# A change to a kernel

A Trainium2 kernel in Tile for eight cores. Each change is traced through the code before it is run; then its result is given, and at the end why.

## The inputs

From the reference program:

~~~python
kernel_name = 'mk_seq_preln_d1_jaxref_r8_9670b2'
~~~

The reference program's inputs, by name, type and shape, before any split over the cores:

~~~text
L0_attn_x: bfloat16 [16, 256, 128]
L0_attn_Wq: bfloat16 [128, 128]
L0_attn_Wk: bfloat16 [128, 128]
L0_attn_Wv: bfloat16 [128, 128]
L0_attn_Wo: bfloat16 [128, 128]
L0_ffn_Wqkv: bfloat16 [6, 128, 3072]
L0_ffn_q_scale: bfloat16 [6, 64]
L0_ffn_k_scale: bfloat16 [6, 64]
L0_ffn_Wo: bfloat16 [6, 1024, 128]
L0_ffn_ln_g: bfloat16 [6, 128]
L0_ffn_ln_b: bfloat16 [6, 128]
L0_ffn_W1: bfloat16 [6, 128, 682]
L0_ffn_b1: bfloat16 [6, 682]
L0_ffn_W2: bfloat16 [6, 341, 128]
L0_ffn_b2: bfloat16 [6, 128]
~~~

## The kernel

This version passes the check below.

~~~python
import contextlib
import math
import ml_dtypes
import numpy as np
from concourse import bass, mybir
from concourse.alu_op_type import AluOpType as Alu
F32 = mybir.dt.float32
BF = mybir.dt.bfloat16
Act = mybir.ActivationFunctionType
AX = mybir.AxisListType
DEPTH = 6
NEG = -1.0e30
def input_shard_spec():
    return {"L0_attn_x": (("core_a", "core_b", "hbm"), None, None)}
def _consts():
    cols = {}
    parts = []
    def add(name, arr):
        a = np.zeros((128, arr.shape[1]), np.float32)
        a[: arr.shape[0]] = arr
        o = sum(p.shape[1] for p in parts)
        cols[name] = (o, arr.shape[1])
        parts.append(a)
    add("ident", np.eye(128))
    add("ones", np.full((128, 128), 1.0 / 128))
    add("center", np.eye(128) - 1.0 / 128)
    p = np.arange(128)
    add("tri", np.where(p[None, :] > p[:, None], NEG, 0))
    E4 = np.zeros((128, 2, 32))
    for which in range(2):
        for half in range(2):
            E4[half * 64:(half + 1) * 64, which, 2 * half + which] = 1
    add("E", E4.reshape(128, 64))
    pm = np.zeros((128, 128))
    pm[p, p ^ 32] = 1
    add("perm", pm)
    m = np.zeros((128, 2, 4, 2, 32), np.float32)
    a = p % 32
    b = np.arange(32)
    m[:, :, :, 0, :] = np.where(b[None, :] < a[:, None], NEG, 0)[:, None, None]
    m[:, :, :, 1, :] = np.where(b[None, :] > a[:, None], NEG, 0)[:, None, None]
    m[:32, 0, :, 0, :] = NEG
    add("lmask", m.reshape(128, 512))
    return np.concatenate(parts, 1).astype(ml_dtypes.bfloat16), cols
def _rope():
    half = np.arange(0, 64, 2, dtype=np.float64)
    inv = 1.0 / 10000.0 ** (half / 64)
    t = np.arange(256, dtype=np.float64)
    fr = t[:, None] * inv[None, :]
    base = (half + 0.4 * 64) / (1.4 * 64)
    power = (t - 128) / 16
    sc = base[None, :] ** power[:, None]
    cos, sin = np.cos(fr), np.sin(fr)
    out = np.zeros((128, 4, 256), np.float32)
    for which in range(2):
        s = sc if which == 0 else 1.0 / sc
        C = np.concatenate([cos * s, cos * s], 1).T
        S = np.concatenate([sin * s, -sin * s], 1).T
        out[:64, 2 * which] = C
        out[64:, 2 * which] = C
        out[:64, 2 * which + 1] = S
        out[64:, 2 * which + 1] = S
    kb = np.full((128, 1), 0.5 * math.log(LNS), np.float32)
    for c in range(4):
        kb[[32 * c, 32 * c + 2]] += math.log(8.0)
    cap = np.full((128, 1), 1e12, np.float32)
    for c in range(4):
        cap[[32 * c, 32 * c + 2]] *= 8.0
    tiny = np.full((128, 1), LNS * 1e-33, np.float32)
    return np.concatenate([out.reshape(128, 1024), kb, cap, tiny], 1).astype(np.float32)
def kernel(tc, ins, outs):
    with contextlib.ExitStack() as es:
        _Kernel(tc, ins, outs, es).run()
CH = [(0, 128), (128, 256), (341, 469), (469, 597), (256, 341), (597, 682)]
LNS = 65536.0
class _Kernel:
    def __init__(self, tc, ins, outs, es):
        self.tc, self.nc, self.ins, self.out = tc, tc.nc, ins, outs[0]
        self.cst = es.enter_context(tc.sbuf_pool(name="cst", bufs=1))
        self.wp = es.enter_context(tc.sbuf_pool(name="wp", bufs=2))
        self.dr = es.enter_context(tc.tile_pool(name="dr", bufs=2, space=bass.MemoryType.DRAM))
        self.ps = es.enter_context(tc.psum_pool(name="ps", bufs=3))
        self.wk = es.enter_context(tc.sbuf_pool(name="wk", bufs=2))
        self.W = {}
        self.cur = 0
        self.last_tab = None
        self.at = [(-1, 0), (-1, 0)]
        self.ready = 0
    def bank(self, tag, name, dt=F32):
        bufs = BANKS[tag]
        return self.ps.tile([128, 512 if dt == F32 else 1024], dt, name="%s_%d" % (name, self.cur), tag="ps_" + tag, bufs=bufs)
    def tab_op(self, ins):
        if self.last_tab is not None:
            self.tc.add_manual_dep(ins.ins, self.last_tab.ins.name, mybir.DependencyInfo(
                mybir.DependencyClass.NoSync, mybir.DependencyReason.DATA), reason="table order")
        self.last_tab = ins
        return ins
    def act(self, *a, **k):
        return self.tab_op(self.nc.scalar.activation(*a, **k))
    def C(self, name, rows=128):
        o, n = self.cc[name]
        return self.cb[:rows, o:o + n]
    def eng(self, e):
        return {"v": self.nc.vector, "p": self.nc.gpsimd, "s": self.nc.scalar}[e]
    def copy(self, e, dst, src):
        if e == "s":
            self.nc.scalar.copy(dst, src)
        else:
            self.eng(e).tensor_copy(dst, src)
    def queue(self, e):
        return {"y": self.nc.sync, "p": self.nc.gpsimd, "s": self.nc.scalar}[e]
    def pc(self, i, l):
        return self.pcol[:, i, l:l + 1]
    def setup(self):
        nc, ins, cst = self.nc, self.ins, self.cst
        cb_np, self.cc = _consts()
        cdram = nc.inline_tensor(cb_np, name="cbf")
        rdram = nc.inline_tensor(_rope(), name="rope")
        self.tab_op(nc.scalar.preload_act_table_set("natural_log_exp_and_others"))
        self.xrow = cst.tile([128, 2, 2, 128], BF, name="xrow")
        self.cb = cst.tile([128, cb_np.shape[1]], BF, name="cb")
        self.w0 = cst.tile([128, 4, 128], BF, name="w0")
        nc.sync.dma_start(self.xrow[:, 0], ins["L0_attn_x"][0, :, :].rearrange("(p i) d -> p i d", i=2))
        nc.scalar.dma_start(self.cb[:, 0:512], cdram[:, 0:512])
        for i, n in enumerate(["Wq", "Wk", "Wv", "Wo"]):
            (nc.sync if i % 2 else nc.scalar).dma_start(self.w0[:, i, :], ins["L0_attn_" + n][:, :])
        nc.sync.dma_start(self.xrow[:, 1], ins["L0_attn_x"][1, :, :].rearrange("(p i) d -> p i d", i=2))
        nc.sync.dma_start(self.cb[:, 512:], cdram[:, 512:])
        prow = cst.tile([6, 64 + 64 + 128 + 128 + 682 + 128], BF, name="prow")
        off = 0
        poff = {}
        for key, src, n in (("qs", "L0_ffn_q_scale", 64), ("ks", "L0_ffn_k_scale", 64), ("g", "L0_ffn_ln_g", 128),
                            ("b", "L0_ffn_ln_b", 128), ("b1", "L0_ffn_b1", 682), ("b2", "L0_ffn_b2", 128)):
            poff[key] = off
            nc.gpsimd.dma_start(prow[:, off:off + n], ins[src][:, :])
            off += n
        self.prow, self.poff = prow, poff
        rope = cst.tile([128, 1027], F32, name="rope")
        self.rope = rope[:, 0:1024].rearrange("p (a b c) -> p a b c", a=2, b=2)
        self.kb = rope[:, 1024:1027]
        self.load_layer(0)
        nc.sync.dma_start(rope[:], rdram[:, :])
        self.load_layer(1)
        self.epsb = cst.tile([128, 1], F32, name="epsb")
        nc.vector.memset(self.epsb[:], 1e-5)
        self.xs = {}
        for b in range(2):
            for k in range(2):
                t = cst.tile([128, 256], BF, name="xs%d%d" % (b, k))
                nc.vector.memset(t[64:128, 0:1], 0.0)
                self.xs[b, k] = t
        self.x1 = [cst.tile([128, 256], F32, name="x1_%d" % b) for b in range(2)]
        self.sres = [cst.tile([128, 256], F32, name="sres%d" % b) for b in range(2)]
        self.mine = [cst.tile([128, 256], BF, name="mine%d" % b) for b in range(2)]
        self.w0T = cst.tile([128, 4, 128], BF, name="w0T")
        self.w0p = cst.tile([128, 2, 16, 32], BF, name="w0p")
        nc.vector.memset(self.w0p[:], 0.0)
    def params(self):
        nc = self.nc
        pst = self.bank("s", "pst")
        self.pcol = self.cst.tile([128, 11, 6], F32, name="pcol")
        self.lnb = self.cst.tile([128, 6], BF, name="lnb")
        specs = [(i, h, k, 0, 64) for i, k in enumerate(("qs", "ks")) for h in (0, 64)]
        specs += [(2, 0, "g", 0, 128), (3, 0, "b", 0, 128), (4, 0, "b2", 0, 128)]
        specs += [(5 + i, 0, "b1", a, b) for i, (a, b) in enumerate(CH)]
        for i, o, k, a, b in specs:
            nc.tensor.matmul(pst[o:o + b - a, i * 6:i * 6 + 6], self.prow[:, self.poff[k] + a:self.poff[k] + b],
                             self.ident[:6, :6], start=True, stop=True)
        nc.vector.tensor_copy(self.pcol[:, 0:9, :], pst[:, 0:54].rearrange("p (a b) -> p a b", b=6))
        nc.vector.tensor_copy(self.pcol[:85, 9:11, :], pst[:85, 54:66].rearrange("p (a b) -> p a b", b=6))
        nc.vector.tensor_copy(self.lnb[:], self.pcol[:, 3, :])
    def load_layer(self, l):
        if l >= DEPTH:
            return
        nc, wp, ins = self.nc, self.wp, self.ins
        q = self.queue(PLACE["wq"] if l > 1 else "y")
        w = {}
        w["qkv"] = wp.tile([128, 3072], BF, name="qkv")
        q.dma_start(w["qkv"][:], ins["L0_ffn_Wqkv"][l, :, :])
        w["o"] = wp.tile([128, 8, 128], BF, name="wo")
        src = ins["L0_ffn_Wo"][l, :, :].rearrange("(g j d) n -> j d g n", g=4, j=4)
        for j in range(4):
            half, k = j // 2, j % 2
            q.dma_start(w["o"][half * 64:half * 64 + 64, k * 4:k * 4 + 4, :], src[j])
        w["1"] = wp.tile([128, 682], BF, name="w1")
        q.dma_start(w["1"][:], ins["L0_ffn_W1"][l, :, :])
        w["2"] = wp.tile([128, 3, 128], BF, name="w2")
        q.dma_start(w["2"][:, 0:2, :], ins["L0_ffn_W2"][l, 0:256, :].rearrange("(c p) n -> p c n", p=128))
        q.dma_start(w["2"][:85, 2, :], ins["L0_ffn_W2"][l, 256:341, :])
        self.W[l] = w
    def prep_layer(self, l, eng):
        if l >= DEPTH:
            return
        self.ready = l + 1
        nc, wp, w = self.nc, self.wp, self.W[l]
        w["tab"] = wp.tile([128, 2, 2, 256], BF, name="tab", bufs=2)
        for i in (1, 0):
            eng.tensor_scalar(w["tab"][:, i], self.rope[:, i], self.pc(i, l), None, Alu.mult)
        w["1g"] = wp.tile([128, 682], BF, name="w1g", bufs=2)
        eng.tensor_scalar(w["1g"][:], w["1"][:], self.pc(2, l), None, Alu.mult)
        pb = self.bank("s", "pb")
        for i, (a, b) in enumerate(CH):
            nc.tensor.matmul(pb[:b - a, i:i + 1], w["1"][:, a:b], self.lnb[:, l:l + 1], start=True, stop=True)
        w["bias"] = wp.tile([128, 6], F32, name="bias")
        nc.vector.tensor_tensor(w["bias"][:, 0:4], pb[:, 0:4], self.pcol[:, 5:9, l], Alu.add)
        nc.vector.tensor_tensor(w["bias"][:85, 4:6], pb[:85, 4:6], self.pcol[:85, 9:11, l], Alu.add)
    def ahead(self):
        n = len(self.W)
        if n < DEPTH and min(self.at) >= (n - 2, len(STEPS) - 1) and self.at[0] >= (n - 1, AHEAD[0]):
            self.load_layer(n)
        n = self.ready
        if 2 <= n < len(self.W) and self.at[0] >= (n - 1, AHEAD[1]):
            self.prep_layer(n, self.eng(PLACE["prep"][2]))
    def layernorm(self, b, src_b, src_sub, out_dt):
        nc, wk = self.nc, self.wk
        pm = self.bank(TAG["pm"], "pm")
        if out_dt == BF:
            nc.tensor.matmul(pm[:, 0:256], self.center, src_b, start=True, stop=True)
            xc = pm[:, 0:256]
        else:
            nc.tensor.matmul(pm[:, 0:256], self.ones, src_b, start=True, stop=True)
            xc = wk.tile([128, 256], out_dt, name="xc%d" % b, bufs=1)
            nc.vector.tensor_tensor(xc[:], src_sub, pm[:, 0:256], Alu.subtract)
        sq = wk.tile([128, 256], BF, name="lnsq%d" % b)
        if out_dt == BF or PLACE["lnsq"][0] == "s":
            nc.scalar.activation(sq[:], xc[:], Act.Square)
        else:
            nc.vector.tensor_tensor(sq[:], xc[:], xc[:], Alu.mult)
        nc.tensor.matmul(pm[:, 256:512], self.ones, sq[:], start=True, stop=True)
        ve = wk.tile([128, 256], F32, name="ve%d" % b, bufs=1)
        self.act(ve[:], pm[:, 256:512], Act.Ln, bias=self.epsb[:])
        rs = wk.tile([128, 256], out_dt, name="rs%s%d" % ("f" if out_dt == F32 else "b", b), bufs=1)
        self.act(rs[:], ve[:], Act.Exp, scale=-0.5)
        return xc, rs
    def shift(self, b, k):
        nc, xs, s = self.nc, self.xs[b, k], self.sres[b]
        self.copy(PLACE["shift"][2 * k], xs[0:64, :], s[0:64, :])
        self.copy(PLACE["shift"][2 * k + 1], xs[64:128, 1:256], s[64:128, 0:255])
        return xs
    def w0_prep(self):
        nc = self.nc
        pw = self.bank("s", "pw", BF)
        for i in range(4):
            nc.tensor.transpose(pw[:, i * 128:(i + 1) * 128], self.w0[:, i, :], self.ident)
        nc.vector.tensor_copy(self.w0T[:], pw[:, 0:512].rearrange("p (a b) -> p a b", a=4))
        nc.vector.tensor_copy(self.w0p[:, :, :, 0:8], self.w0T[:, 0:2, :].rearrange("p a (h d) -> p a h d", d=8))
    def first(self, b):
        nc, wk, ident = self.nc, self.wk, self.ident
        pxt = self.bank("s", "pxt", BF)
        for i in range(2):
            nc.tensor.transpose(pxt[:, i * 128:(i + 1) * 128], self.xrow[:, b, i, :], ident)
        x0 = wk.tile([128, 256], F32, name="x0_%d" % b, bufs=1)
        xb0 = wk.tile([128, 256], BF, name="xb0_%d" % b, bufs=1)
        pv_ = pxt[:, 0:256].rearrange("p (i q) -> p q i", i=2)
        nc.vector.tensor_copy(xb0[:].rearrange("p (q i) -> p q i", i=2), pv_)
        nc.scalar.copy(x0[:].rearrange("p (q i) -> p q i", i=2), pv_)
        yield 1.0
        xc, rs = self.layernorm(b, xb0[:], x0[:], BF)
        xn = wk.tile([128, 256], BF, name="xn0_%d" % b, bufs=1)
        nc.vector.tensor_tensor(xn[:], xc[:], rs[:], Alu.mult)
        yield 1.5
        if b == 0:
            self.w0_prep()
        qkT = wk.tile([128, 2, 4, 256], BF, name="qkT%d" % b, bufs=1, tag="kt%d" % b)
        for g2 in range(2):
            for which in range(2):
                pq = self.bank(TAG["pq"], "pq")
                for k in range(2):
                    g = g2 * 2 + k
                    nc.tensor.matmul(pq[:, k * 256:(k + 1) * 256],
                                     self.w0p[:, which, 4 * g:4 * g + 4, :].rearrange("p a b -> p (a b)"), xn[:],
                                     start=True, stop=True)
                dst = qkT[:, which, 2 * g2:2 * g2 + 2, :].rearrange("p a b -> p (a b)")
                f = 1.0 if which else 1.0 / math.sqrt(8.0)
                if PLACE["qk0"][2 * g2 + which] == "s":
                    nc.scalar.activation(dst, pq[:], Act.Copy, scale=f)
                else:
                    nc.vector.tensor_scalar(dst, pq[:], f, None, Alu.mult)
            yield L0["proj"]
        v9 = wk.tile([128, 2, 16, 9], BF, name="v9_%d" % b, bufs=1)
        nc.gpsimd.memset(v9[:], 1.0)
        pvv = self.bank(TAG["pvv"], "pvv")
        for t in range(2):
            nc.tensor.matmul(pvv[:, t * 128:(t + 1) * 128], xn[:, t * 128:(t + 1) * 128], self.w0T[:, 2, :],
                             start=True, stop=True)
        nc.vector.tensor_copy(v9[:, :, :, 0:8], pvv[:, 0:256].rearrange("p (t h d) -> p t h d", t=2, d=8))
        yield 0.5
        po = self.bank("o", "po0")
        nmx = wk.tile([128, 16, 3], F32, name="nmx%d" % b, bufs=1)
        nm1 = wk.tile([128, 16], F32, name="nm1_%d" % b, bufs=1)
        S, P = {}, {}
        def scores(h):
            s = S[h] = self.bank(TAG["s0"][h % 4], "s0")
            g, j = h // 4, h % 4
            r = slice(32 * j, 32 * j + 8)
            tri2 = self.C("tri").unsqueeze(1).to_broadcast([128, 2, 128])
            nc.tensor.matmul(s[:, 0:512].rearrange("p (a b) -> p a b", b=256)[:, :, 0:128], self.ident, tri2, start=True,
                             stop=False, skip_group_check=True)
            nc.tensor.matmul(s[:, 0:128], qkT[r, 0, g, 0:128], qkT[r, 1, g, 0:128], start=False, stop=False,
                             skip_group_check=True)
            nc.tensor.matmul(s[:, 128:384], qkT[r, 0, g, 128:256], qkT[r, 1, g, 0:256], start=False, stop=True,
                             skip_group_check=True)
            nc.vector.tensor_reduce(nmx[:, h, :], s[:, 0:384].rearrange("p (a b) -> p a b", a=3), AX.X, Alu.max,
                                    negate=True)
            self.eng(PLACE["nm1"][h]).tensor_tensor(nm1[:, h:h + 1], nmx[:, h, 1:2], nmx[:, h, 2:3], Alu.min)
        def soft(h):
            if h % 2 == 0:
                P[h // 2] = wk.tile([128, 1024], BF, name="P0_%d" % b, tag="P%d" % b)[:, 0:768].rearrange("p (a b) -> p a b", a=2)
            p = P[h // 2]
            s = S.pop(h)
            self.act(p[:, h % 2, 0:128], s[:, 0:128], Act.Exp, bias=nmx[:, h, 0:1])
            self.act(p[:, h % 2, 128:384], s[:, 128:384], Act.Exp, bias=nm1[:, h:h + 1])
        def pv(hp):
            p = P.pop(hp)
            ptp = self.bank("s", "ptp", BF)
            for i in range(6):
                nc.tensor.transpose(ptp[:, i * 128:(i + 1) * 128], p[:, i // 3, (i % 3) * 128:(i % 3 + 1) * 128],
                                    ident)
            pt = wk.tile([128, 1280], BF, name="pt0_%d" % b, tag="PT%d" % b)[:, 0:768].rearrange("p (a b) -> p a b", a=2)
            dst = pt.rearrange("p a b -> p (a b)")
            self.copy(PLACE["pt0"][hp], dst, ptp[:, 0:768])
            for k in range(2):
                h = 2 * hp + k
                o0 = po[:, h * 9:h * 9 + 9]
                o1 = po[:, 144 + h * 9:144 + h * 9 + 9]
                nc.tensor.matmul(o0, pt[:, k, 0:128], v9[:, 0, h, :], start=True, stop=True)
                nc.tensor.matmul(o1, pt[:, k, 128:256], v9[:, 0, h, :], start=True, stop=False)
                nc.tensor.matmul(o1, pt[:, k, 256:384], v9[:, 1, h, :], start=False, stop=True)
        d1, d2 = L0["lag"]
        for h in range(16 + d2):
            if h < 16:
                scores(h)
            if d1 <= h < 16 + d1:
                soft(h - d1)
            if h >= d2 and (h - d2) % 2 == 0 and h - d2 < 16:
                pv((h - d2) // 2)
            yield L0["head"]
        aT = wk.tile([128, 256], BF, name="aT%d" % b, bufs=1)
        pat = self.bank("s", "pat", BF)
        rd = wk.tile([128, 2, 16], F32, name="rd0_%d" % b, bufs=1)
        pov = po[:, 0:288].rearrange("p (t h d) -> p t h d", t=2, d=9)
        nc.vector.reciprocal(rd[:], pov[:, :, :, 8])
        ar = wk.tile([128, 2, 16, 8], BF, name="ar0_%d" % b, bufs=1)
        for t in range(2):
            nc.vector.tensor_tensor(ar[:, t], pov[:, t, :, 0:8], rd[:, t].unsqueeze(2).to_broadcast([128, 16, 8]),
                                    Alu.mult)
            nc.tensor.transpose(pat[:, t * 128:(t + 1) * 128], ar[:, t].rearrange("p h d -> p (h d)"), ident)
        nc.vector.tensor_copy(aT[:], pat[:, 0:256])
        yield 1.0
        py0 = self.bank("s", "py0")
        nc.tensor.matmul(py0[:, 0:256], self.w0T[:, 3, :], aT[:], start=True, stop=True)
        x1 = self.x1[b]
        nc.vector.tensor_tensor(x1[:], x0[:], py0[:, 0:256], Alu.add)
        nc.vector.tensor_copy(xb0[:], x1[:])
        yield 1.0
        xc, rs = self.layernorm(b, xb0[:], x1[:], F32)
        nc.vector.tensor_tensor(self.sres[b][:], xc[:], rs[:], Alu.mult)
        yield 1.0
    def layer(self, b, l):
        nc, wk, ident, w = self.nc, self.wk, self.ident, self.W[l]
        qkv, tab = w["qkv"], w["tab"]
        xs = self.shift(b, 0)
        yield 0.5
        kt = wk.tile([128, 8, 256], BF, name="kt%d" % b, bufs=1, tag="kt%d" % b)
        qt = wk.tile([128, 8, 256], BF, name="qt%d" % b, bufs=1)
        raws, sqs, rbs = {}, {}, {}
        def raw(which, c2):
            gp = c2 // 2
            if gp not in sqs:
                sqs[gp] = wk.tile([128, 2, 4, 256], BF, name="sq%d" % b, bufs=1)
            p = self.bank(TAG["pA"], "pA")
            for k in range(2):
                base = 1024 * which + (2 * c2 + k) * 128
                nc.tensor.matmul(p[:, k * 256:(k + 1) * 256], qkv[:, base:base + 128], xs[:], start=True, stop=True)
            a = raws[which, c2] = wk.tile([128, 2, 256], BF, name="a%d" % b, bufs=8)
            self.copy(PLACE["a"][2 * c2 + which], a[:].rearrange("p a b -> p (a b)"), p[:])
            sq = sqs[gp][:, which, 2 * (c2 % 2):2 * (c2 % 2) + 2, :]
            e = PLACE["sq"][2 * c2 + which]
            if e == "s":
                nc.scalar.activation(sq.rearrange("p a b -> p (a b)"), p[:], Act.Square)
            else:
                self.eng(e).tensor_tensor(sq, a[:], a[:], Alu.mult)
        def rr(gp):
            sq = sqs.pop(gp)
            pss = self.bank(TAG["pss"], "pss")
            for which in range(2):
                for c4 in range(4):
                    nc.tensor.matmul(pss[32 * c4:32 * c4 + 32, 0:256], self.C("E")[:, which * 32:which * 32 + 32],
                                     sq[:, which, c4, :], start=(which == 0), stop=(which == 1), skip_group_check=True)
            ln = wk.tile([128, 256], F32, name="lnss%d" % b)
            self.act(ln[:], pss[:, 0:256], Act.Ln, scale=LNS, bias=self.kb[:, 2:3])
            r = wk.tile([128, 256], BF, name="r%d" % b)
            self.act(r[:], ln[:], Act.Exp, scale=-0.5, bias=self.kb[:, 0:1])
            nc.vector.tensor_scalar(r[:], r[:], self.kb[:, 1:2], None, Alu.min)
            rd = self.dr.tile([128, 256], BF, name="rd%d" % b)
            self.queue(PLACE["rq"][0]).dma_start(rd[:], r[:])
            rb = rbs[gp] = wk.tile([128, 4, 2, 256], BF, name="rb%d" % b, bufs=2)
            rv = rd[:].rearrange("(c x w) t -> x c (w t)", x=16, w=2)
            for hh in range(2):
                self.queue(PLACE["rq"][1 + hh]).dma_start(rb[64 * hh:64 * hh + 64].rearrange("p c w t -> p c (w t)"),
                                  rv[hh].unsqueeze(0).to_broadcast([64, 4, 512]))
        def rot(which, c2):
            a = raws.pop((which, c2))
            o = 2 * (c2 % 2)
            rb = rbs[c2 // 2][:, o:o + 2, which, :]
            mode = PLACE["rot"][2 * c2 + which]
            if mode != "o":
                ar = wk.tile([128, 2, 256], BF, name="ar%d" % b, bufs=2)
                self.eng(mode).tensor_tensor(ar[:], a[:], rb, Alu.mult)
                a = ar
            u = wk.tile([128, 2, 2, 256], BF, name="u%d" % b, bufs=3)
            self.eng(PLACE["u"][2 * c2 + which]).tensor_tensor(u[:], a[:].unsqueeze(1).to_broadcast([128, 2, 2, 256]),
                                    tab[:, which].unsqueeze(2).to_broadcast([128, 2, 2, 256]), Alu.mult)
            p = self.bank(TAG["pR"], "pR")
            nc.tensor.matmul(p[:], ident, u[:, 0].rearrange("p a b -> p (a b)"), start=True, stop=False)
            nc.tensor.matmul(p[:], self.C("perm"), u[:, 1].rearrange("p a b -> p (a b)"), start=False, stop=True)
            dst = (qt if which == 0 else kt)[:, 2 * c2:2 * c2 + 2, :]
            if mode != "o":
                nc.scalar.copy(dst.rearrange("p a b -> p (a b)"), p[:])
            else:
                nc.vector.tensor_tensor(dst, rb, p[:].rearrange("p (a b) -> p a b", a=2), Alu.mult)
        v4 = wk.tile([128, 8, 256], BF, name="v4_%d" % b, bufs=1)
        wv = qkv[:, 2048:3072].rearrange("p (g j d) -> p j g d", g=4, j=4)
        def values(w2):
            pv = self.bank(TAG["pv4"], "pv4")
            for wi in range(2):
                for j in range(4):
                    wd = 2 * w2 + wi
                    nc.tensor.matmul(pv[32 * j:32 * j + 32, wi * 256:wi * 256 + 256],
                                     xs[:, 32 * wd:32 * wd + 32], wv[:, j], start=True, stop=True)
            self.copy(PLACE["v4"][w2], v4[:, 2 * w2:2 * w2 + 2, :].rearrange("p a b -> p (a b)"), pv[:])
        Ps, Pns, PTs, Ss = {}, {}, {}, {}
        def s1(gp, half):
            pS = self.bank("s", "pS")
            nc.tensor.matmul(pS[:], ident, self.C("lmask"), start=True, stop=False, skip_group_check=True)
            hp = slice(64 * half, 64 * half + 64)
            for wd in range(8):
                t, gq = wd // 4, wd % 4
                for c4 in range(4):
                    c = 4 * gp + c4
                    col = (t * 4 + c4) * 64
                    o = slice(32 * gq, 32 * gq + 32)
                    lo = 32 if wd == 0 else 0
                    nc.tensor.matmul(pS[o, col + lo:col + 64], qt[hp, c, 32 * wd:32 * wd + 32],
                                     kt[hp, c, 32 * wd - 32 + lo:32 * wd + 32], start=False, stop=False,
                                     skip_group_check=True)
            nm = wk.tile([128, 8], BF, name="nm%d" % b)
            nc.vector.tensor_reduce(nm[:], pS[:].rearrange("p (a b) -> p a b", b=64), AX.X, Alu.max, negate=True)
            Ss[gp, half] = pS, nm
        def s2(gp, half):
            pS, nm = Ss.pop((gp, half))
            if half == 0:
                Ps[gp] = wk.tile([128, 1024], BF, name="P%d" % b, tag="P%d" % b)[:].rearrange("p (x a h b) -> p x a h b", x=2, a=8, h=2)
            P = Ps[gp]
            nc.tensor.matmul(pS[:], ident, nm[:].unsqueeze(2).to_broadcast([128, 8, 64]), start=False, stop=True,
                             skip_group_check=True)
            self.act(P[:, :, :, half, :].rearrange("p x a b -> p a x b"),
                     pS[:].rearrange("p (a x b) -> p a x b", a=8, x=2), Act.Exp)
        def norm(gp, half):
            eng = self.eng(PLACE["pn"][2 * gp + half])
            P = Ps[gp]
            if half == 0:
                Pns[gp] = wk.tile([128, 2, 8, 2, 32], BF, name="Pn%d" % b)
            den = wk.tile([128, 8], F32, name="den%d" % b)
            if PLACE["den"][2 * gp + half] == "v":
                nc.vector.tensor_reduce(den[:], P[:, :, :, half, :].rearrange("p x a b -> p a x b"), AX.XY, Alu.add)
            else:
                pp = wk.tile([128, 8, 32], F32, name="pp%d" % b)
                nc.gpsimd.tensor_tensor(pp[:], P[:, 0, :, half, :], P[:, 1, :, half, :], Alu.add)
                nc.vector.tensor_reduce(den[:], pp[:], AX.X, Alu.add)
            rden = wk.tile([128, 8], F32, name="rden%d" % b)
            nc.vector.reciprocal(rden[:], den[:])
            eng.tensor_tensor(Pns[gp][:, :, :, half, :].rearrange("p x a b -> p a x b"),
                              P[:, :, :, half, :].rearrange("p x a b -> p a x b"),
                              rden[:].unsqueeze(2).unsqueeze(3).to_broadcast([128, 8, 2, 32]), Alu.mult)
        def trans(gp):
            Pn = Pns.pop(gp)
            pT = self.bank("s", "pT", BF)
            PT = wk.tile([128, 1280], BF, name="PT%d" % b, tag="PT%d" % b)
            for x_ in range(2):
                for t in range(2):
                    for gh in range(2):
                        a = (t * 2 + gh) * 2
                        o = gh * 512 + (1 - x_) * 256 + t * 128
                        nc.tensor.transpose(pT[:, o:o + 128], Pn[:, x_, a:a + 2, :, :].rearrange("p a h b -> p (a h b)"),
                                            ident)
            for k in range(2):
                self.copy(PLACE["pt"][2 * gp + k], PT[:, 512 * k:512 * k + 512], pT[:, 512 * k:512 * k + 512]) if PLACE["pt"][2 * gp] != PLACE["pt"][2 * gp + 1] else None
            if PLACE["pt"][2 * gp] == PLACE["pt"][2 * gp + 1]:
                self.copy(PLACE["pt"][2 * gp], PT[:, 0:1024], pT[:])
            PTs[gp] = PT
        OT = wk.tile([128, 2, 4, 256], BF, name="OT%d" % b, bufs=1)
        def pvs(gp):
            PT = PTs.pop(gp)
            pO = [self.bank("o", "pO%d" % k) for k in range(2)]
            for gh in range(2):
                g = 2 * gp + gh
                for wd in range(8):
                    for j in range(4):
                        r = slice(32 * j, 32 * j + 32)
                        st = v4[r, wd, g * 64:g * 64 + 64]
                        po = pO[j % 2][64 * (j // 2):64 * (j // 2) + 64, gh * 256:(gh + 1) * 256]
                        base = gh * 512 + 32 * wd
                        if wd == 7:
                            mv = PT[r, base:base + 32]
                            o_ = po[:, 32 * wd:32 * wd + 32]
                        else:
                            mv = PT[r, base:base + 576].rearrange("p (a k) -> p a k", k=288)[:, :, 0:32]
                            o_ = po[:, 32 * wd:32 * wd + 64].rearrange("p (a k) -> p a k", a=2)
                        nc.tensor.matmul(o_, st, mv, start=(wd == 0 and gh == 0), stop=(wd == 7),
                                         skip_group_check=True)
            for k in range(2):
                self.copy(PLACE["ot"][2 * gp + k], OT[:, k, 2 * gp:2 * gp + 2, :].rearrange("p a b -> p (a b)"), pO[k][:])
        sres = self.sres[b]
        def proj():
            py = self.bank(TAG["py"], "py")
            for i in range(4):
                nc.tensor.matmul(py[:, 0:256], w["o"][:, (i // 2) * 4 + i % 2, :], OT[:, i // 2, i % 2, :], start=(i == 0), stop=False)
            for i in range(4):
                nc.tensor.matmul(py[:, 0:256], w["o"][:, (i // 2) * 4 + 2 + i % 2, :], OT[:, i // 2, 2 + i % 2, :], start=False, stop=(i == 3))
            nc.vector.tensor_tensor(sres[:], sres[:], py[:, 0:256], Alu.add)
        box = {}
        def ln():
            x2 = self.shift(b, 1)
            xc, rs = self.layernorm(b, x2[:], x2[:], BF)
            xn = wk.tile([128, 256], BF, name="xn%d" % b, bufs=1)
            nc.vector.tensor_tensor(xn[:], xc[:], rs[:], Alu.mult)
            box["xn"] = xn
        def ffn1():
            xn = box["xn"]
            hid = wk.tile([128, 3, 256], BF, name="hid%d" % b, bufs=1)
            pags, ges = [], []
            for i, (ia, ig) in enumerate(((0, 2), (1, 3), (4, 5))):
                (a0, a1), (g0, g1) = CH[ia], CH[ig]
                n = a1 - a0
                pag = self.bank(TAG["pag"], "pag")
                nc.tensor.matmul(pag[:n, 256:512], w["1g"][:, g0:g1], xn[:], start=True, stop=True)
                nc.tensor.matmul(pag[:n, 0:256], w["1g"][:, a0:a1], xn[:], start=True, stop=True)
                ge = wk.tile([128, 256], BF, name="ge%d" % b, bufs=3)
                self.act(ge[:n], pag[:n, 256:512], Act.Gelu, bias=w["bias"][:n, ig:ig + 1])
                nc.vector.scalar_tensor_tensor(hid[:n, i, :], pag[:n, 0:256], w["bias"][:n, ia:ia + 1], ge[:n], Alu.add,
                                               Alu.mult)
            self.tab_op(nc.scalar.preload_act_table_set("natural_log_exp_and_others"))
            box["hid"] = hid
        def ffn2():
            hid = box["hid"]
            pf = self.bank(TAG["pf"], "pf")
            for i, n in enumerate((128, 128, 85)):
                nc.tensor.matmul(pf[:, 0:256], w["2"][:n, i, :], hid[:n, i, :], start=(i == 0), stop=(i == 2))
            nc.vector.scalar_tensor_tensor(sres[:], pf[:, 0:256], self.pc(4, l), sres[:], Alu.add, Alu.add)
        do = {"raw": raw, "rr": rr, "val": values, "rot": rot, "s1": s1, "s2": s2, "norm": norm, "trans": trans, "pvs": pvs,
              "proj": proj, "ln": ln, "ffn1": ffn1, "ffn2": ffn2}
        for i, (name, *args, cost) in enumerate(STEPS):
            do[name](*args)
            self.at[b] = (l, i)
            self.ahead()
            yield cost
    def last(self, b):
        nc, wk = self.nc, self.wk
        fin = wk.tile([128, 2, 128], BF, name="fin%d" % b, bufs=1)
        tv = lambda t: t[:].rearrange("p (q i) -> p i q", i=2)
        nc.vector.tensor_tensor(fin[:], tv(self.x1[b]), tv(self.sres[b]), Alu.add)
        pfin = self.bank("s", "pfin", BF)
        for i in range(2):
            nc.tensor.transpose(pfin[:, i * 128:(i + 1) * 128], fin[:, i, :], self.ident)
        nc.vector.tensor_copy(self.mine[b][:], pfin[:, 0:256])
        self.gather(b)
        yield 1.0
    def stream(self, b):
        yield from self.first(b)
        for l in range(DEPTH):
            yield from self.layer(b, l)
        yield from self.last(b)
    def run(self):
        nc, tc = self.nc, self.tc
        self.setup()
        self.ident, self.ones, self.center = self.C("ident"), self.C("ones"), self.C("center")
        def extra(g):
            first = True
            n = 0
            for c in g:
                yield c
                n += 1
                if n == L0["prep"][0]:
                    self.params()
                if n == L0["prep"][1]:
                    self.prep_layer(0, self.eng(PLACE["prep"][0]))
                if n == L0["prep"][2]:
                    self.prep_layer(1, self.eng(PLACE["prep"][1]))
        streams = [extra(self.stream(0)), self.stream(1)]
        t = [0.0, OFFSET]
        while streams[0] is not None or streams[1] is not None:
            b = min((i for i in range(2) if streams[i] is not None), key=lambda i: t[i])
            try:
                self.cur = b
                t[b] += next(streams[b])
            except StopIteration:
                streams[b] = None
    def gather(self, b):
        nc, tc = self.nc, self.tc
        every = self.cst.tile([128, 8, 256], BF, name="every%d" % b)
        with tc.collective(replica_groups=[list(range(8))], shared_outs=[every[:]], sems=1) as col:
            (recv,) = col.sems
            col.remote_dma_broadcast_einops(every[:], self.mine[b][:], remote_sem=recv, repeat="R p f -> S p R f")
            col.wait_inc(recv, 16, acquire=[every[:]])
        nc.sync.dma_start(self.out[:, :, :].rearrange("(r s) (p i) d -> s p r (i d)", s=2, i=2)[b], every[:])
OFFSET = 8.0
L0 = {"proj": 1.0, "head": 1.0, "lag": (2, 4), "prep": (14, 14, 14)}
AHEAD = [12, 20]
TAG = {"pm": "u", "pq": "u", "pvv": "u", "pA": "u", "pss": "u", "pR": "u", "pv4": "u", "py": "u", "pag": "u", "pf": "u",
       "s0": "uuuu"}
BANKS = {"u": 3, "s": 2, "o": 2, "w": 1}
PLACE = {"shift": "vvvv", "a": "ssssssss", "sq": "svsvsvsv", "u": "vvvvvvpp", "v4": "ssss", "pt": "vvvv", "ot": "ssss",
         "rq": "yyy", "wq": "y", "pn": "pppv",
         "rot": "oooooooo", "qk0": "svsv", "nm1": "v" * 16, "pt0": "vvsvvsvv", "prep": "vpp", "lnsq": "ss", "den": "vvvv"}
STEPS = [
    ("raw", 1, 0, 1.2), ("raw", 0, 0, 1.2), ("raw", 1, 1, 1.2), ("raw", 0, 1, 1.2), ("rr", 0, 0.0),
    ("raw", 1, 2, 1.2), ("raw", 0, 2, 1.2), ("raw", 1, 3, 1.2), ("raw", 0, 3, 1.2), ("rr", 1, 0.0),
    ("val", 0, 0.8), ("val", 1, 0.8), ("rot", 1, 0, 1.2), ("rot", 0, 0, 1.2), ("rot", 1, 1, 1.2), ("rot", 0, 1, 1.2),
    ("s1", 0, 0, 0.0), ("rot", 1, 2, 1.2), ("s1", 0, 1, 0.0), ("s2", 0, 0, 0.0), ("rot", 0, 2, 1.2), ("s2", 0, 1, 0.0),
    ("norm", 0, 0, 0.0), ("rot", 1, 3, 1.2), ("norm", 0, 1, 0.0), ("rot", 0, 3, 1.2), ("trans", 0, 0.8),
    ("s1", 1, 0, 0.0), ("s1", 1, 1, 0.0), ("val", 2, 1.0), ("s2", 1, 0, 0.0), ("val", 3, 1.0), ("s2", 1, 1, 0.0),
    ("norm", 1, 0, 1.0), ("pvs", 0, 1.0), ("norm", 1, 1, 1.0), ("trans", 1, 1.0), ("pvs", 1, 1.0),
    ("proj", 1.0), ("ln", 1.0), ("ffn1", 1.5), ("ffn2", 1.0),
]
~~~

## The check

Each version is built for the chip and then run in the instruction-level simulator with its race detector on. The run must end, and the outputs must be finite and agree with the reference within bounds. A version can fail by a data race, a semaphore race, a deadlock, NaN or inf, wrong values, a read of memory that it has not written, or a refusal by the build. The simulator fills memory that was never written with NaN and refuses most reads of bytes that still belong to an earlier tile. Tile gives a tile its slot at its first write; tiles of one tag take their slots in the order in which the code first writes them, while other ready work may be reordered; a deadlock over slots is found when the kernel is built. The race detector takes semaphore waits and drains, with what follows from them, as order. Queue order serves between TensorE's matmuls and transposes, except in the row-tile case below; on another engine it does not order a compute instruction's write after an earlier compute instruction's read, whatever the distance. It also counts as data races, when nothing orders them, two engines on one PSUM bank and 32-partition quadrant, reads included; two matmuls from different row tiles of one tiling mode into one bank and quadrant; and two Pool instructions in which different Q7 cores both read or both write the same 16 partitions, the cores being counted from each operand's start partition. A wait on an engine's compute instruction covers its earlier compute instructions. Most reads of SBUF or PSUM bytes last written under another tensor's name are refused, padding included.

## Change 1, to the kernel above

~~~diff
--- before.py
+++ after.py
@@ -289,20 +289,23 @@
         nmx = wk.tile([128, 16, 3], F32, name="nmx%d" % b, bufs=1)
         nm1 = wk.tile([128, 16], F32, name="nm1_%d" % b, bufs=1)
         S, P = {}, {}
-        def scores(h):
-            s = S[h] = self.bank(TAG["s0"][h % 4], "s0")
-            g, j = h // 4, h % 4
-            r = slice(32 * j, 32 * j + 8)
+        def scores(h0):
             tri2 = self.C("tri").unsqueeze(1).to_broadcast([128, 2, 128])
-            nc.tensor.matmul(s[:, 0:512].rearrange("p (a b) -> p a b", b=256)[:, :, 0:128], self.ident, tri2, start=True,
-                             stop=False, skip_group_check=True)
-            nc.tensor.matmul(s[:, 0:128], qkT[r, 0, g, 0:128], qkT[r, 1, g, 0:128], start=False, stop=False,
-                             skip_group_check=True)
-            nc.tensor.matmul(s[:, 128:384], qkT[r, 0, g, 128:256], qkT[r, 1, g, 0:256], start=False, stop=True,
-                             skip_group_check=True)
-            nc.vector.tensor_reduce(nmx[:, h, :], s[:, 0:384].rearrange("p (a b) -> p a b", a=3), AX.X, Alu.max,
-                                    negate=True)
-            self.eng(PLACE["nm1"][h]).tensor_tensor(nm1[:, h:h + 1], nmx[:, h, 1:2], nmx[:, h, 2:3], Alu.min)
+            hs = (h0, h0 + 1)
+            for h in hs:
+                s = S[h] = self.bank(TAG["s0"][h % 4], "s0")
+                nc.tensor.matmul(s[:, 0:512].rearrange("p (a b) -> p a b", b=256)[:, :, 0:128], self.ident, tri2, start=True,
+                                 stop=False, skip_group_check=True)
+            for lo, hi, q in ((0, 128, 0), (128, 384, 128)):
+                for h in hs:
+                    g, j = h // 4, h % 4
+                    r = slice(32 * j, 32 * j + 8)
+                    nc.tensor.matmul(S[h][:, lo:hi], qkT[r, 0, g, q:q + 128], qkT[r, 1, g, 0:hi - lo], start=False,
+                                     stop=(lo > 0), skip_group_check=True)
+            for h in hs:
+                nc.vector.tensor_reduce(nmx[:, h, :], S[h][:, 0:384].rearrange("p (a b) -> p a b", a=3), AX.X, Alu.max,
+                                        negate=True)
+                self.eng(PLACE["nm1"][h]).tensor_tensor(nm1[:, h:h + 1], nmx[:, h, 1:2], nmx[:, h, 2:3], Alu.min)
         def soft(h):
             if h % 2 == 0:
                 P[h // 2] = wk.tile([128, 1024], BF, name="P0_%d" % b, tag="P%d" % b)[:, 0:768].rearrange("p (a b) -> p a b", a=2)
@@ -328,7 +331,7 @@
                 nc.tensor.matmul(o1, pt[:, k, 256:384], v9[:, 1, h, :], start=False, stop=True)
         d1, d2 = L0["lag"]
         for h in range(16 + d2):
-            if h < 16:
+            if h < 16 and h % 2 == 0:
                 scores(h)
             if d1 <= h < 16 + d1:
                 soft(h - d1)
~~~

### Trace

1. Hunks in order.
   - Hunk 1 rewrites `scores`. It now takes `h0` and opens two PSUM tiles of tag `ps_u` (`S[h0]`, `S[h0+1]`). It issues both mask matmuls, then the four QK matmuls alternating heads, then both heads' `nmx` reductions and `nm1` minima. Shapes and column ranges 0:128 and 128:384 are kept.
   - Hunk 2 calls `scores(h)` only for even `h` below 16. `soft` and `pv` keep their lags `(2, 4)`. No semaphore or SBUF tag is touched.

2. Indices. The loop `((0, 128, 0), (128, 384, 128))` gives a moving operand of 128 columns, `qkT[r, 1, g, 0:128]`, then 256 columns, `0:256`. The stationary operands are columns 0:128 and 128:256. These equal the removed lines. For `h0`=0 the rows are 0:8 and 32:40, for `h0`=2 they are 64:72 and 96:104, and for `h0`=14, `g`=3 and the rows are again 64:72 and 96:104. Every head from 0 to 15 gets its scores once, before `soft(h)`: head 1 at trip 0 and used at trip 3, head 15 at trip 14 and used at trip 17. Values are unchanged.

3. Do alternating row tiles collide in one bank? Heads `h` and `h+1` start at different 32-row positions, so their matmuls run in different row tiles. The Trainium skill's PSUM page makes two such writes into one bank × quadrant a collision. Here each head writes `S[h]`, its own tile of `[128, 512]` F32, which is a whole bank, and two live tiles hold two slots. Both matmuls of one head use the same row tile. The separate banks close this.

4. Accumulation bits. Each bank gets one `start=True` mask matmul, which clears the whole 2 KiB bank's bits and writes columns 0:128 and 256:384. QK columns 0:128 and 256:384 then add, while 128:256 find clear bits and overwrite. Two banks have two independent bit sets, so interleaving the heads harms nothing.

5. Slot demand. `BANKS["u"]` is 3, shared by both streams, because `bank` uses `tag="ps_" + tag`. A score tile is released after its two Exps in `soft`. At trip 2, `scores(2)` opens S2 and S3 while S0 and S1 are still open, which is four tiles for three slots. Is that alone a deadlock? S3's mask matmul waits for S0's release. `soft(0)` is traced later, but it reads only S0, `nmx`, `nm1` and a fresh `P` slot. Its table predecessors were traced earlier and need no later slot. It is ready work and may run ahead, so S3 gets its slot. Stream 0 by itself does not lock.

6. The second stream must be placed beside this. `t = [0.0, OFFSET]` with `OFFSET = 8.0`, and `min` takes index 0 on a tie. Stream 0 spends 1.0, 1.5, 1.0, 1.0 and 0.5 before the head loop, so trip `h` is traced at time 5 + `h`. Stream 1 traces its transposes at 8 and its layernorm at 9.0. At 9.0 stream 0 goes first, with trip 4.

7. Trace at 9.0, stream 0, trip 4: `scores(4)` opens S4 and S5; then comes `soft(2)`; then `pv(0)`, which uses tags `s` and `o`. Stream 1 follows with `layernorm(b, xb0[:], x0[:], BF)`, which opens `pm = self.bank(TAG["pm"], "pm")`, tag `u`. It then traces `self.act(ve[:], pm[:, 256:512], Act.Ln, ...)` and the `rs` Exp. Only at 10.0 does stream 0 trace trip 5 with `soft(3)`.

8. The `ps_u` sequence by first write is therefore S0, S1, S2, S3, S4, S5, pm. (The earlier `pm`, `pq` and `pvv` tiles of stream 0 finish without needing the head softmax.) Three slots give:
   - S3 enters after `soft(0)`;
   - S4 enters after `soft(1)`;
   - S5 enters after `soft(2)`;
   - pm enters after one of `soft(3)`, `soft(4)`, `soft(5)`, since S3, S4 and S5 then hold all three slots.

9. Can `soft(3)` run before stream 1's layernorm? Its Exps go through `self.act`, hence `tab_op`, which adds `add_manual_dep(ins.ins, self.last_tab.ins.name, ... NoSync ...)` on the previous table instruction. `last_tab` belongs to the kernel object, so one chain spans both streams. In trace order the chain is `soft(2)`'s two Exps, stream 1's Ln, stream 1's Exp, then `soft(3)`'s first Exp. So `soft(3)` must follow Ln. `soft(4)` and `soft(5)` come later still on the same chain.

10. Can Ln run without pm's slot? No. It reads `pm[:, 256:512]`, written by the `ones` matmul from `sq`, which itself is the Square of `pm[:, 0:256]`. The first write to pm is the `center` matmul, and that write needs the slot. The cycle is: pm's first write waits for S3, S4 or S5 to be released; each release waits for `soft(3)` or a later soft; each of these waits for Ln; Ln waits for pm.

11. Could reordering break the cycle by writing pm before S5? First writes of one tag keep the code's order, and S5 precedes pm there. `soft(2)` at trip 4 frees only S2, whose slot S5 takes. No unrelated `u` tile is alive to be freed instead. The cycle does not depend on timing.

12. The same instant in the old code, as a check of the count: at 9.0 `scores(4)` opened only S4, and `soft(2)` freed S2. Only S3 and S4 then remained, so pm had the third slot and Ln could run. The extra tile S5 is exactly the difference.

13. Remaining places. `nmx[:, h, :]` and `nm1[:, h:h + 1]` are still written by the Vector engine before their readers, under the same names. The `P` tag keeps its two slots: `P[2]` first appears in `soft(4)` at trip 6, after `pv(0)` was traced at trip 4. Later overlap of the two head loops also relies on the shared chain, but the lock at time 9.0 comes before it.

14. Weighing. Values, banks and accumulation bits hold. The one fault is the slot cycle at stream 1's first layernorm, certain on every schedule that keeps the tag order and the table chain. It should be found when the kernel is built, before any simulation. The forecast is a deadlock.

Verdict before the run: it deadlocks (chance of passing: 4 in 100).

### Result

The version deadlocked.

~~~text
concourse.bass_interp.DeadlockException: Deadlock detected!
Tile pm_1_289 (needed by I-290, InstMatmult from kernel.py::218) is waiting for a slot of tag 'ps_u' of pool 'ps' (bufs=3); all of that tag's slots are held by s0_0_237, s0_0_259, s0_0_261.
Tile qkv_2153 (needed by I-2154, InstDMACopy from kernel.py::179) is waiting for a slot of tag 'qkv' (without tag= or offset=, a tile's tag is its name) of pool 'wp' (bufs=2); all of that tag's slots are held by qkv_128, qkv_141.
Tile wo_2155 (needed by I-2156, InstDMACopy from kernel.py::184) is waiting for a slot of tag 'wo' (without tag= or offset=, a tile's tag is its name) of pool 'wp' (bufs=2); all of that tag's slots are held by wo_130, wo_143.
Tile w1_2160 (needed by I-2161, InstDMACopy from kernel.py::186) is waiting for a slot of tag 'w1' (without tag= or offset=, a tile's tag is its name) of pool 'wp' (bufs=2); all of that tag's slots are held by w1_135, w1_148.
Tile w2_2162 (needed by I-2163, InstDMACopy from kernel.py::188) is waiting for a slot of tag 'w2' (without tag= or offset=, a tile's tag is its name) of pool 'wp' (bufs=2); all of that tag's slots are held by w2_137, w2_150.
If the tiles on a line above must be live at the same time, raise bufs= for their tag or give some of them another tag.
Core 0, ins I-292, InstActivation from kernel.py::226 deadlocked waiting for instruction I-290, InstMatmult from kernel.py::218 to complete in instruction I-292
Core 0, ins I-293, InstMatmult from kernel.py::229 deadlocked waiting for instruction I-292, InstActivation from kernel.py::226 to complete in instruction I-293
Core 0, ins I-295, InstActivation from kernel.py::99 deadlocked waiting for instruction I-293, InstMatmult from kernel.py::229 to complete in instruction I-295
Core 0, ins I-295, InstActivation from kernel.py::99 deadlocked waiting for instruction I-292, InstActivation from kernel.py::226 to start in instruction I-295
[cut]
~~~

## Trying a fix

Step 10 found this cycle: pm_1_289 is stream 1's pm, and s0_0_237, s0_0_259 and s0_0_261 are S3, S4 and S5, filling bufs=3 of ps_u. I-295 is Ln. The repair must release S3 on the table chain before Ln; a shorter softmax lag does.

~~~diff
--- before.py
+++ after.py
@@ -609,5 +609,5 @@
         nc.sync.dma_start(self.out[:, :, :].rearrange("(r s) (p i) d -> s p r (i d)", s=2, i=2)[b], every[:])
 OFFSET = 8.0
-L0 = {"proj": 1.0, "head": 1.0, "lag": (2, 4), "prep": (14, 14, 14)}
+L0 = {"proj": 1.0, "head": 1.0, "lag": (1, 4), "prep": (14, 14, 14)}
 AHEAD = [12, 20]
 TAG = {"pm": "u", "pq": "u", "pvv": "u", "pA": "u", "pss": "u", "pR": "u", "pv4": "u", "py": "u", "pag": "u", "pf": "u",
~~~

At 9.0 trip 4 now traces soft(3), so only S4 and S5 are open and pm gets the third slot. Between trips a stream holds at most two score tiles, as before the change. P[i] is first written at trip 2i+1, after pv(i-2) at trip 2i, so two P slots suffice. When both head loops overlap, at most one older tile has a later chain position. The margin at pm is exact, and a race hidden by the deadlock remains a small risk. Chance of passing: 91 in 100.

The patched version passed the check.

The run confirms the forecast: the paired `scores` builds and passes in the simulator, and it was not run on a chip. The patch cures the cycle by tracing every `soft` of both streams one trip earlier, not `soft(3)` alone. It gives up one trip of lag between `scores` and `soft`. The try's "must release S3 on the table chain before Ln" is too strict: a fourth `ps_u` slot, which was not run, would also give this pm room, and of eight banks seven are used.

## Why change 1 failed

The deciding rule is that first writes of one tag keep the code's order, a stated rule of the check, while `tab_op` keeps one `last_tab` order for both streams. The two orders may conflict only while a slot stays free for the tile that comes next on the table chain. Before the change one score tile was opened per trip, so stream 0 held two of the three slots between trips and one remained for `pm`. With the pair and a lag of two, S3, S4 and S5 held all three after trip 4, and the `soft` calls that free them stood behind stream 1's Ln, which needs `pm`.

On a chip. The build stops while the instructions are being ordered, so no program exists and nothing reaches a chip.

The trace in hindsight. The forecast was right. Steps 8 to 10 decided it, and they hold. Step 12's recount holds too: in the old code S3 and S4 alone were open at 9.0. The patched version keeps the paired `scores` and passes, which bears out the closures of steps 3 and 4 in the simulator. The failing run could not test step 13's remark on the later overlap of the head loops, since the build stopped first; the patched version ran that overlap only with the lags `(1, 4)`.

To carry over. When a change opens tiles of a shared tag earlier or frees them later, list that tag's first writes across both interleaved streams in trace order. Then check whether the instruction that frees a slot is chained, here by `tab_op`, behind one that needs the next slot.
